# A change to a kernel

A Trainium2 kernel in raw Bass. Each change is traced through the code before it is run; then its result is given, and at the end why.

## The inputs

The reference program's inputs, by name, type and shape:

~~~text
L0_attn_x: float32 [32, 256, 128]
L0_attn_w_qkv: float32 [384, 128]
L0_attn_w_out: float32 [128, 128]
L0_attn_b_out: float32 [128]
L0_attn_random_features: float32 [64, 8]
L0_ffn_wqkv: float32 [2, 128, 1536]
L0_ffn_q_scale: float32 [2, 64]
L0_ffn_k_scale: float32 [2, 64]
L0_ffn_wo: float32 [2, 512, 128]
L0_ffn_ln_g: float32 [2, 128]
L0_ffn_ln_b: float32 [2, 128]
L0_ffn_w1: float32 [2, 128, 682]
L0_ffn_b1: float32 [2, 682]
L0_ffn_w2: float32 [2, 341, 128]
L0_ffn_b2: float32 [2, 128]
~~~

## The kernel

This version passes the check below. Parts that the changes do not touch are left out, as marked.

~~~python
from contextlib import ExitStack
import numpy as np
import concourse.bass as bass
from concourse import mybir
F32 = mybir.dt.float32
BF16 = mybir.dt.bfloat16
ALU = mybir.AluOpType
ACT = mybir.ActivationFunctionType
AX = mybir.AxisListType
P = 128
TPB = 2
ROWS = 257
HEADS_A, DIM_A, FEAT = 16, 8, 64
GH = 8
HEADS, DH, WIN = 8, 64, 64
UH = 4
EPS_LN, EPS_A = 1e-5, 1e-6
MASKED = -2.0 ** 100
# ... lines 19 to 32 left out
def window_masks():
# ... lines 34 to 36 left out
    before = np.where(i > j, MASKED, 0.0)
    odd = np.concatenate([before, own], 1)
    even = np.concatenate([own, before], 1)
    first = np.concatenate([own, np.full((WIN, WIN), MASKED)], 1)
    both = [np.concatenate([first, odd], 0), np.concatenate([even, odd], 0)]
# ... lines 42 to 49 left out
def build(nc, x, w_qkv, w_out, b_out, rf, wqkv, q_scale, k_scale, wo, ln_g, ln_b, w1, b1, w2, b2, out,
          upto=5):
    B, N, D = x.shape
    assert N == TPB * P and D == P
    L, _, QKV = wqkv.shape
    INNER = QKV // 3
# ... lines 56 to 65 left out
    with ExitStack() as ctx:
        def sb(name, shape, dt=F32):
            return ctx.enter_context(nc.sbuf_tensor(name, shape, dt))
        def sem(name):
            return ctx.enter_context(nc.semaphore(name))
        x1_d = nc.dram_tensor("x1_d", [B, N, D], F32, kind="Internal").ap()
        y_d = [nc.dram_tensor(f"y{n}_d", [B, ROWS, D], F32, kind="Internal").ap() for n in range(2 * L)]
        ident = sb("ident", [P, P])
# ... lines 74 to 87 left out
        wo_s = sb("wo_s", [P, L, INNER // P, D])
# ... lines 89 to 97 left out
        bank = [pairs[n // 2][:, 512 * (n % 2):512 * (n % 2) + 512] for n in range(8)]
# ... lines 99 to 107 left out
        def load(eng, dst, src):
            eng.dma_start(dst, src).then_inc(w_in, 16)
            n_w[0] += 16
        block = ctx.enter_context(nc.Block())
        def setup_sync(sp):
# ... lines 113 to 141 left out
            for n in range(2 * L):
                sp.dma_start(y_d[n][:, 0, :], zrow[:, :]).then_inc(zero_out, 16)
        def setup_gpsimd(pool):
            nc.gpsimd.memset(ident[:], 0.0).then_inc(set_c, 1)
# ... lines 146 to 149 left out
        def setup_vector(dve):
# ... lines 151 to 153 left out
            nc.vector.tensor_copy(ident_b[:], ident[:]).then_inc(set_done, 1)
# ... lines 155 to 167 left out
            nc.vector.memset(vt[:], 1.0).then_inc(set_done, 1)
            nc.vector.memset(ve[:], 1.0).then_inc(set_done, 1)
        N_SET = 1 + 4 * L + 4 + 4
        def setup_tensor(pe):
            pe.wait_ge(set_c, 2)
            pe.wait_ge(w_in, n_w[0])
            for c in range(4):
                nc.tensor.transpose(bank[c][:, 0:P], wq_raw[:, c, :], ident[:]).then_inc(set_ps, 1)
        def setup_done(eng):
            eng.wait_ge(set_done, N_SET)
            eng.wait_ge(set_c, 3)
            eng.wait_ge(w_in, n_w[0])
# ... lines 180 to 212 left out
        FT = 2 * TPB
        f_h = sb("f_h", [P, 2, FT, D])
        f_y = sb("f_y", [P, 2, FT, D])
        f_x1 = sb("f_x1", [P, 2, FT, D])
# ... lines 217 to 233 left out
        yt = sb("yt", [P, 2, TPB, D])
        hT = sb("hT", [P, N])
# ... lines 236 to 245 left out
        qrot = sb("qrot", [P, TPB, INNER])
        krot = sb("krot", [P, TPB, INNER])
        qT = sb("qT", [P, TPB, 4, P])
        kT = sb("kT", [P, 4, TPB, P])
        vt = sb("vt", [P, 2, TPB, HEADS, DH + 1])
        ve = sb("ve", [P, 2, HEADS, DH + 1])
        mx = sb("mx", [P, 2, UH])
        nb = sb("nb", [P, 2, UH])
        pr = sb("pr", [P, 2, UH, P])
        pT = sb("pT", [P, 2, UH, P])
# ... lines 256 to 266 stand in the diff
        def until(eng, s, v):
            if isinstance(v, int) and v <= 0:
                return
            eng.wait_ge(s, v)
        def apart(eng):
            eng.sem_inc(passed, 1)
        def inv_std(pool, ve, rs, mv, stats_ready, v, ve_sem, rs_sem):
            until(pool, stats_ready, v)
            apart(pool)
            nc.gpsimd.tensor_scalar(ve, mv, EPS_LN, None, ALU.add).then_inc(ve_sem, 1)
            pool.wait_ge(ve_sem, v)
            nc.gpsimd.tensor_tensor(rs, ve, half_neg[:, 0:ve.shape[-1]], ALU.pow).then_inc(rs_sem, 1)
        def stats(dve, src, st, mv, tiles, st_sem, v, mv_sem):
            for t in range(tiles):
                nc.vector.bn_stats(st[:, t, :], src[:, t, :]).then_inc(st_sem, 1)
# ... lines 282 to 299 left out
        def par_of(i, odd):
            return i % 2 if isinstance(i, int) else int(odd)
        def a_sync(sp, i, ahead, now, behind, odd=True):
# ... lines 303 to 318 left out
        def a_pool(pool, i, ahead, now, behind, odd=True):
# ... lines 320 to 322 left out
            if behind:
                n = i - 1
                inv_std(pool, a_ve2[:], a_rs2[:], a_mv2[:, :, 1], A["mv2"], n + 1, A["ve2"], A["rs2"])
                pool.wait_ge(A["yn"], n + 1)
                pool.wait_ge(A[f"xr_in{1 - p}"], 16 * half_count(n))
                until(pool, A[f"out{1 - p}"], 32 * (half_count(n) - 1))
                nc.gpsimd.tensor_tensor(a_x1[:, 1 - p], a_y2[:], xr[:, 1 - p], ALU.add).then_inc(A["x1"], 1)
                inv_std(pool, a_ve3[:], a_rs3[:], a_mv3[:, :, 1], A["mv3"], n + 1, A["ve3"], A["rs3"])
        def a_act(act, i, ahead, now, behind, odd=True):
# ... lines 332 to 339 left out
            if now:
                act.wait_ge(A["xT_ps"], i + 1)
                nc.scalar.copy(a_xT[:], bank[6][:, 0:N]).then_inc(A["xT"], 1)
# ... lines 343 to 363 left out
            if behind:
                act.wait_ge(A["oT_ps"], n + 1)
                nc.scalar.copy(a_oT[:], bank[6][:, 0:N]).then_inc(A["oT"], 1)
# ... lines 367 to 371 left out
        def a_pe(pe, i, ahead, now, behind, odd=True):
# ... lines 373 to 426 left out
            if behind:
# ... lines 428 to 433 left out
                m.then_inc(A["o_ps"], 1)
                pe.wait_ge(A["o"], n + 1)
                pe.wait_ge(A["v"], i + 1 if now else i)
                for t in range(TPB):
                    m = nc.tensor.transpose(bank[6][:, t * P:(t + 1) * P], a_o[:, t, :], ident[:])
                m.then_inc(A["oT_ps"], 1)
                pe.wait_ge(A["oT"], n + 1)
# ... lines 441 to 443 left out
                m.then_inc(A["w_ps"], 1)
# ... lines 445 to 450 left out
        def a_dve(dve, i, ahead, now, behind, odd=True):
            p = par_of(i, odd)
            n = i - 1
            if ahead:
                dve.wait_ge(A[f"x_in{1 - p}"], 16 * half_count(i + 1))
# ... lines 456 to 465 left out
            if ahead:
                dve.wait_ge(A["rs"], i + 2)
# ... lines 468 to 473 left out
                dve.sem_inc(A["xn"], 1)
            if behind:
                o = bank[7][:, 160:448].rearrange("p (h c) -> p h c", c=9)
                rd = a_rd[:].rearrange("p t h -> p (t h)")
                dve.wait_ge(A["o_ps"], n + 1)
                nc.vector.tensor_scalar(rd, o[:, :, 8], EPS_A, None, ALU.add).then_inc(A["rd"], 1)
# ... lines 480 to 486 left out
                dve.wait_ge(A["w_ps"], n + 1)
                nc.vector.tensor_tensor(a_y[:], bank[6][:, N:2 * N].rearrange("p (t d) -> p t d", d=D),
                                        bout[:].unsqueeze(1).broadcast_to([P, TPB, D]), ALU.add).then_inc(A["y"], 1)
# ... lines 490 to 495 left out
                j.then_inc(A["yn"], 1)
# ... lines 497 to 499 left out
                until(dve, A[f"out{1 - p}"], 32 * (half_count(n) - 1))
                for t in range(TPB):
                    j = normal(a_yo[:, 1 - p], a_x1[:, 1 - p], a_mv3, a_rs3, t)
                j.then_inc(A["yo"], 1)
# ... lines 504 to 510 stand in the diff
                until(sp, T["hT_ps"], 2 * (n - 1))
                for c, row in ((0, 1), (1, 0)):
                    sp.dma_start(hs[:, p, :, 64 * c:64 * c + 64],
                                 y_d[2 * l][bass.ds(i, 1), row:row + N, 64 * c:64 * c + 64].rearrange(
                                     "b (t p) d -> p (b t) d", p=P)).then_inc(T[f"h_in{p}"], 16)
            if behind:
                b = i - 1
                n = l * B + b
# ... lines 519 to 531 stand in the diff
                for t in range(TPB):
                    pool.wait_ge(T["ss"], 2 * n + t + 1)
                    apart(pool)
                    nc.gpsimd.tensor_scalar(ss[:, p, t, :], ss[:, p, t, :], 1e-24, None, ALU.max
                                            ).then_inc(T["ssm"], 1)
                    pool.wait_ge(T["ssm"], 2 * n + t + 1)
# ... lines 538 to 541 left out
                    rotary(nc.gpsimd, pool, qraw[:, t, :], m1q, m2q, qrot[:, t, :], l, 0, t, T["qm"],
                           2 * (2 * n + t + 1), T["qT_ps"], 2 * (n - 1) + t + 1 if not isinstance(n, int) or n else 0,
                           T["qrot"])
        def rotary(on, eng, src, m1, m2, dst, l, a, t, m_sem, m_count, read_sem, read_count, done):
# ... lines 546 to 551 left out
                sin = ltab[:, l, a + 1, t, 32 * c:32 * c + 32].unsqueeze(1).broadcast_to([P, HEADS, DH // 2])
                on.tensor_tensor(d4[:, :, c, :], s4[:, :, 1 - c, :], sin, ALU.mult).then_inc(m_sem, 1)
# ... lines 554 to 560 stand in the diff
            def exps(u):
                act.wait_ge(T["nb"], 4 * n + u + 1)
                until(act, T["pT_ps"], 4 * n + u - 1)
                for j in range(UH):
                    h = 2 * j + u % 2
                    e = nc.scalar.activation(pr[:, u % 2, j, :], bank[u % 2][:, j * P:(j + 1) * P], ACT.Exp,
                                             bias=nb[:, u % 2, j:j + 1], scale=rr[:, 1 - p, u // 2, h:h + 1])
                e.then_inc(T["p"], 1)
            def qk_in(t):
                act.wait_ge(T["q_ps"], 2 * n1 + t + 1)
                until(act, T["qrot"], 2 * (n1 - 1) + t + 1 if not isinstance(n1, int) or n1 else 0)
                nc.scalar.copy(qraw[:, t, :], bank[6 + t][:])
                until(act, T["ss"], 2 * n1 + t)
                nc.scalar.activation(sq[:, 0:INNER], bank[6 + t][:], ACT.Square).then_inc(T["q"], 1)
                act.wait_ge(T["k_ps"], 2 * n1 + t + 1)
                until(act, T["kn"], 2 * (n1 - 1) + t + 1 if not isinstance(n1, int) or n1 else 0)
                nc.scalar.copy(kraw[:, t, :], bank[7 - t][:])
                nc.scalar.activation(sq[:, INNER:], bank[7 - t][:], ACT.Square).then_inc(T["k"], 1)
            def v_in(t):
                act.wait_ge(T["v_ps"], 2 * n1 + t + 1)
                until(act, T["o_ps"], 4 * (n1 - 1))
                v = bank[6 + t][:].rearrange("p (h d) -> p h d", d=DH)
# ... lines 583 to 625 stand in the diff
            def peak(u):
                dve.wait_ge(T["s_ps"], 4 * n + u + 1)
# ... lines 628 to 632 left out
                                               in1=rr[:, 1 - p, u // 2, u % 2:HEADS:2], op0=ALU.mult, op1=ALU.mult
                                               ).then_inc(T["nb"], 1)
# ... lines 635 to 647 stand in the diff
            def squares(t):
                dve.wait_ge(T["k"], 2 * n1 + t + 1)
                nc.vector.tensor_reduce(ss[:, p, t, :], sq[:].rearrange("p (h d) -> p h d", d=DH), AX.X, ALU.add
                                        ).then_inc(T["ss"], 1)
            def keys(t):
                dve.wait_ge(T["rr"], 2 * n1 + t + 1)
                until(dve, T["krot"], 2 * n1 + t)
                nc.vector.tensor_tensor(kn[:].rearrange("p (h d) -> p h d", d=DH),
                                        kraw[:, t, :].rearrange("p (h d) -> p h d", d=DH),
                                        rr[:, p, t, HEADS:].unsqueeze(2).broadcast_to([P, HEADS, DH]), ALU.mult
                                        ).then_inc(T["kn"], 1)
# ... lines 659 to 701 stand in the diff
            def turn(src, t, b, into):
                for j in range(4):
                    m = nc.tensor.transpose(bank[b][:, j * P:(j + 1) * P], src[:, t, j * P:(j + 1) * P], ident[:])
                m.then_inc(into, 1)
            def project(t):
                pe.wait_ge(T["hT"], 2 * n1 + t + 1)
                if t == 0:
                    until(pe, T["k"], 2 * n1)
                else:
                    pe.wait_ge(T["k"], 2 * n1 + 1)
                nc.tensor.matmul(bank[6 + t][:], hT[:, t * P:(t + 1) * P], wqkv_s[:, l, 0:INNER],
                                 start=True, stop=True).then_inc(T["q_ps"], 1)
                until(pe, T["v"], 2 * n1 + t)
                nc.tensor.matmul(bank[7 - t][:], hT[:, t * P:(t + 1) * P], wqkv_s[:, l, INNER:2 * INNER],
                                 start=True, stop=True).then_inc(T["k_ps"], 1)
                pe.wait_ge(T["q"], 2 * n1 + t + 1)
                nc.tensor.matmul(bank[6 + t][:], hT[:, t * P:(t + 1) * P], wqkv_s[:, l, 2 * INNER:],
                                 start=True, stop=True).then_inc(T["v_ps"], 1)
            def scores(u):
                t, b = u // 2, bank[u % 2]
                pe.wait_ge(T["qT"], 2 * n + t + 1)
                pe.wait_ge(T["kT"], 2 * n + t + 1)
                until(pe, T["p"], 4 * n + u - 1)
                nc.tensor.matmul(b[:], ident_b[:], masks[:, t, :], start=True, stop=False, skip_group_check=True)
                for j in range(UH):
                    r, c = 64 * (u % 2), j
                    own = kT[r:r + 64, c, 1 - t, :]
                    for w in range(2):
                        q = qT[r:r + 64, t, c, 64 * w:64 * w + 64]
# ... lines 731 to 733 left out
                        elif t == 0:
                            nc.tensor.matmul(o[:, 0:64], q, own[:, 0:64], start=False, stop=True,
                                             skip_group_check=True)
                        else:
                            both = kT[r:r + 64, c, :, :].rearrange("p t (w k) -> p (t w) k", k=64)[:, 0:4:3, :]
                            nc.tensor.matmul(o, q, both, start=False, stop=True, skip_group_check=True)
# ... lines 740 to 848 stand in the diff
            for k in range(2):
                b = 2 * i + k
                tt = slice(TPB * k, TPB * k + TPB)
                for c, row in ((0, 1), (1, 0)):
                    sp.dma_start(f_h[:, p, tt, 64 * c:64 * c + 64],
                                 y_d[2 * l + 1][bass.ds(b, 1), row:row + N, 64 * c:64 * c + 64].rearrange(
                                     "b (t p) d -> p (b t) d", p=P)).then_inc(G[f"in{p}"], 16)
                sp.dma_start(f_y[:, p, tt, :], y_d[2 * l + 1][bass.ds(b, 1), 1:ROWS, :].rearrange(
                    "b (t p) d -> p (b t) d", p=P)).then_inc(G[f"in{p}"], 16)
                if l == L - 1:
                    sp.dma_start(f_x1[:, p, tt, :], x1_d[bass.ds(b, 1)].rearrange("b (t p) d -> p (b t) d", p=P)
                                 ).then_inc(G[f"in{p}"], 16)
        def f_in_count(l, i):
            return 96 * (M // 2 * l) + (96 if l < L - 1 else 128) * half_count(i)
        def f_store(sp, l, i, odd=False):
            p = par_of(i, odd)
            m = l * M + i
            src, ready = (f_o, "o") if l == L - 1 else (f_yn, "yn")
            until(sp, G[ready], i + 1 if l == L - 1 else m + 1)
            for k in range(2):
                tt = slice(TPB * k, TPB * k + TPB)
                if l == L - 1:
                    dst = out[bass.ds(2 * i + k, 1)]
                else:
                    dst = y_d[2 * l + 2][bass.ds(2 * i + k, 1), 1:ROWS, :]
                sp.dma_start(dst.rearrange("b (t p) d -> p (b t) d", p=P), src[:, p, tt, :]
                             ).then_inc(G[f"out{p}"], 16)
        def f_pool(pool, l, i, odd=False):
            p = par_of(i, odd)
            m = l * M + i
            inv_std(pool, f_ve[:], f_rs[:], f_mv[:, :, 1], G["mv"], m + 1, G["ve"], G["rs"])
            until(pool, G["yn"], m - 1)
            nc.gpsimd.tensor_tensor(f_yb[:, p], f_y[:, p], b2_s[:, l, :].unsqueeze(1).broadcast_to([P, FT, D]),
                                    ALU.add).then_inc(G["yb"], 1)
        def f_pool_end(pool, l, i, odd=False):
            if l == L - 1:
                p = par_of(i, odd)
                inv_std(pool, f_ve2[:], f_rs2[:], f_mv2[:, :, 1], G["mv2"], i + 1, G["ve2"], G["rs2"])
                pool.wait_ge(G["ln"], i + 1)
                until(pool, G[f"out{p}"], 32 * (M // 2 * l) + 32 * (half_count(i) - 1))
                nc.gpsimd.tensor_tensor(f_o[:, p], f_ln[:], f_x1[:, p], ALU.add).then_inc(G["o"], 1)
        def f_act(act, l, i, odd=False):
            m = l * M + i
            for c in range(HC):
                w = HW[c]
                act.wait_ge(G["g_ps"], HC * m + c + 1)
                until(act, G["u"], HC * m + c - 1)
                nc.scalar.activation(f_g[0:w, c % 2, :], bank[2 + c % 2][0:w, :], ACT.Gelu,
                                     bias=b1_s[0:w, l, 1, c:c + 1]).then_inc(G["g"], 1)
        def f_dve_in(dve, l, i, odd=False):
            p = par_of(i, odd)
            m = l * M + i
            dve.wait_ge(G[f"in{p}"], f_in_count(l, i))
            until(dve, G["rs"], m)
            stats(dve, f_h[:, p], f_st, f_mv, FT, G["st"], FT * (m + 1), G["mv"])
            dve.wait_ge(G["rs"], m + 1)
            until(dve, G["hT_ps"], m)
            for t in range(FT):
                j = normal(f_xn, f_h[:, p], f_mv, f_rs, t)
            j.then_inc(G["xn"], 1)
        def f_dve_turned(dve, l, i, odd=False):
            p = par_of(i, odd)
            m = l * M + i
            dve.wait_ge(G["hT_ps"], m + 1)
            until(dve, G["a_ps"], HC * (m - 1))
            nc.vector.tensor_scalar(f_hT[:, p, :], bank[0][:], lngb[:, l, 0:1], lngb[:, l, 1:2], ALU.mult, ALU.add
                                    ).then_inc(G["hT"], 1)
        def f_dve_gate(dve, l, i, odd=False):
            p = par_of(i, odd)
            m = l * M + i
            until(dve, G["w_ps"], m - 1)
            for c in range(HC):
                w = HW[c]
                dve.wait_ge(G["g"], HC * m + c + 1)
                dve.wait_ge(G["a_ps"], HC * m + c + 1)
                nc.vector.scalar_tensor_tensor(out=f_u[0:w, p, c, :], in0=bank[4 + c % 2][0:w, :],
                                               scalar=b1_s[0:w, l, 0, c:c + 1], in1=f_g[0:w, c % 2, :],
                                               op0=ALU.add, op1=ALU.mult).then_inc(G["u"], 1)
        def f_dve_out(dve, l, i, odd=False):
            p = par_of(i, odd)
            m = l * M + i
            dve.wait_ge(G["yb"], m + 1)
            dve.wait_ge(G["w_ps"], m + 1)
# ... lines 932 to 935 left out
            nc.vector.tensor_tensor(f_yn[:, p].rearrange("p t d -> p (t d)"), f_yb[:, p].rearrange("p t d -> p (t d)"),
                                    bank[6 + p][:], ALU.add).then_inc(G["yn"], 1)
            if l == L - 1:
                dve.wait_ge(G["yn"], m + 1)
# ... lines 940 to 946 left out
        def f_pe_turn(pe, l, i, odd=False):
            m = l * M + i
            pe.wait_ge(G["xn"], m + 1)
            until(pe, G["hT"], m)
            for t in range(FT):
                j = nc.tensor.transpose(bank[0][:, t * P:(t + 1) * P], f_xn[:, t, :], ident[:])
            j.then_inc(G["hT_ps"], 1)
        def f_pe_up(pe, l, i, odd=False):
            p = par_of(i, odd)
            m = l * M + i
            pe.wait_ge(G["hT"], m + 1)
            for c in range(HC):
                w = HW[c]
                k = HC * m + c
                until(pe, G["g"], k - 1 if c else k)
                nc.tensor.matmul(bank[2 + c % 2][0:w, :], w1_s[:, l, HID + c * P:HID + c * P + w], f_hT[:, p, :],
                                 start=True, stop=True).then_inc(G["g_ps"], 1)
                until(pe, G["u"], k - 1 if c else k)
                nc.tensor.matmul(bank[4 + c % 2][0:w, :], w1_s[:, l, c * P:c * P + w], f_hT[:, p, :],
                                 start=True, stop=True).then_inc(G["a_ps"], 1)
        def f_pe_down(pe, l, i, odd=False):
            p = par_of(i, odd)
            m = l * M + i
            pe.wait_ge(G["u"], HC * (m + 1))
            until(pe, G["yn"], m - 1)
            for t in range(FT):
                for c in range(HC):
# ... lines 974 to 987 stand in the diff
        def _(sp):
            setup_sync(sp)
            steps(sp, lambda *a, **k: a_sync(sp, *a, **k))
            for p in range(2):
                sp.wait_ge(A[f"out{p}"], 16 * B)
            sp.wait_ge(zero_out, 16 * 2 * L)
# ... lines 994 to 1012 stand in the diff
        @block.gpsimd
        def _(pool):
            setup_gpsimd(pool)
            setup_done(pool)
            steps(pool, lambda *a, **k: a_pool(pool, *a, **k))
            for l in range(L):
# ... lines 1019 to 1029 stand in the diff
            steps(act, lambda *a, **k: a_act(act, *a, **k))
            for l in range(L):
# ... lines 1032 to 1039 stand in the diff
            setup_done(dve)
            steps(dve, lambda *a, **k: a_dve(dve, *a, **k))
            for l in range(L):
# ... lines 1043 to 1057 stand in the diff
            setup_done(pe)
            steps(pe, lambda *a, **k: a_pe(pe, *a, **k))
            for l in range(L):
# ... lines 1061 to 1072 stand in the diff
def kernel(**inputs):
    import numpy as _np
    import concourse.bacc as _bacc
# ... lines 1076 to 1088 left out
~~~

## The check

Each version is built for the chip and then run in the instruction-level simulator with its race detector on. The run must end, and the outputs must be finite and agree with the reference within bounds. A version can fail by a data race, a semaphore race, a deadlock, NaN or inf, wrong values, a read of memory that it has not written, or a refusal by the build. The simulator fills memory that was never written with NaN and refuses most reads of bytes that still belong to an earlier tile. The race detector takes semaphore waits and drains, with what follows from them, as order. Queue order serves between TensorE's matmuls and transposes, except in the row-tile case below; on another engine it does not order a compute instruction's write after an earlier compute instruction's read, whatever the distance. It also counts as data races, when nothing orders them, two engines on one PSUM bank and 32-partition quadrant, reads included; two matmuls from different row tiles of one tiling mode into one bank and quadrant; and two Pool instructions in which different Q7 cores both read or both write the same 16 partitions, the cores being counted from each operand's start partition. A wait on an engine's compute instruction covers its earlier compute instructions. Most reads of SBUF or PSUM bytes last written under another tensor's name are refused, padding included.

## Change 1, to the kernel above

~~~diff
--- before.py
+++ after.py
@@ -256,11 +256,11 @@
         rl = sb("rl", [P, 2, UH])
         ot = sb("ot", [P, TPB, INNER])
         oT = sb("oT", [P, TPB, 4, P])
-        yn = sb("yn", [P, TPB, D])
+        yn = sb("yn", [P, 2, TPB, D])
         T = {k: sem("T_" + k) for k in (
             "h_in0", "h_in1", "y_in0", "y_in1", "hT_ps", "hT", "q_ps", "k_ps", "v_ps", "q", "k", "v", "ss", "rr",
             "kn", "km", "krot", "qm", "qrot", "qT_ps", "qT", "kT_ps", "kT", "s_ps", "mx", "nb", "p", "pT_ps", "pTa",
-            "pTb", "o_ps", "rl", "o", "oT_ps", "oT", "w_ps", "yn", "out", "ssm")}
+            "pTb", "o_ps", "rl", "o", "oT_ps", "oT", "w_ps", "yn", "out0", "out1", "ssm")}
         G = {k: sem("F_" + k) for k in (
             "in0", "in1", "st", "mv", "ve", "rs", "xn", "hT_ps", "hT", "g_ps", "a_ps", "g", "u", "yb", "w_ps", "yn",
             "st2", "mv2", "ve2", "rs2", "ln", "o", "out0", "out1")}
@@ -504,7 +504,7 @@
         def half_count(n):
             return n // 2 + 1
         MASK_FIRST = True
-        def t_sync(sp, l, i, now, behind, odd=True):
+        def t_sync(sp, l, i, now, behind, tail, odd=True):
             p = par_of(i, odd)
             if now:
                 n = l * B + i
@@ -519,13 +519,13 @@
                 until(sp, T["yn"], 2 * (n - 1))
                 sp.dma_start(yt[:, 1 - p], y_d[2 * l][bass.ds(b, 1), 1:ROWS, :].rearrange(
                     "b (t p) d -> p (b t) d", p=P)).then_inc(T[f"y_in{1 - p}"], 16)
-        def t_store(sp, l, i, odd=True):
-            b = i - 1
-            n = l * B + b
-            sp.wait_ge(T["yn"], 2 * (n + 1))
-            sp.dma_start(y_d[2 * l + 1][bass.ds(b, 1), 1:ROWS, :].rearrange("b (t p) d -> p (b t) d", p=P), yn[:]
-                         ).then_inc(T["out"], 16)
-        def t_pool(pool, l, i, now, behind, odd=True):
+            if tail:
+                b = i - 2
+                n = l * B + b
+                sp.wait_ge(T["yn"], 2 * (n + 1))
+                sp.dma_start(y_d[2 * l + 1][bass.ds(b, 1), 1:ROWS, :].rearrange("b (t p) d -> p (b t) d", p=P),
+                             yn[:, p]).then_inc(T[f"out{p}"], 16)
+        def t_pool(pool, l, i, now, behind, tail, odd=True):
             p = par_of(i, odd)
             if now:
                 n = l * B + i
@@ -554,7 +554,7 @@
             eng.wait_ge(m_sem, m_count)
             until(eng, read_sem, read_count)
             on.tensor_tensor(dst, m1[:], m2[:], ALU.add).then_inc(done, 1)
-        def t_act(act, l, i, now, behind, odd=True):
+        def t_act(act, l, i, now, behind, tail, odd=True):
             p = par_of(i, odd)
             n1 = l * B + i
             n = n1 - 1
@@ -583,43 +583,44 @@
                 nc.scalar.copy(vt[:, p, t, :, 0:DH], v)
                 r = 64 * (1 - t)
                 nc.scalar.copy(ve[r:r + 64, p, :, 0:DH], v[r:r + 64]).then_inc(T["v"], 1)
-            if behind:
-                for t in range(TPB):
-                    act.wait_ge(T["qT_ps"], 2 * n + t + 1)
-                    nc.scalar.copy(qT[:, t].rearrange("p j n -> p (j n)"), bank[2][:]).then_inc(T["qT"], 1)
+            def turned_q(t):
+                act.wait_ge(T["qT_ps"], 2 * n + t + 1)
+                nc.scalar.copy(qT[:, t].rearrange("p j n -> p (j n)"), bank[2][:]).then_inc(T["qT"], 1)
+            def turned_p(u):
+                act.wait_ge(T["pT_ps"], 4 * n + u + 1)
+                until(act, T["o_ps"], 4 * n + u - 1)
+                nc.scalar.copy(pT[:, 1].rearrange("p j n -> p (j n)"), bank[3][:]).then_inc(T["pTb"], 1)
+            def turned_o(k, t):
+                act.wait_ge(T["oT_ps"], 2 * k + t + 1)
+                nc.scalar.copy(oT[:, t].rearrange("p j n -> p (j n)"), bank[2][:]).then_inc(T["oT"], 1)
             if now:
                 for t in range(TPB):
                     act.wait_ge(T["hT_ps"], 2 * n1 + t + 1)
                     until(act, T["v_ps"], 2 * n1 - 1 + t)
                     nc.scalar.copy(hT[:, t * P:(t + 1) * P], bank[2 + t][:, 0:P]).then_inc(T["hT"], 1)
             if behind:
+                turned_q(0)
+            if now:
+                qk_in(0)
+                v_in(0)
+            if tail:
+                turned_o(n - 1, 1)
+            if behind:
                 exps(0)
-            if now:
-                qk_in(0)
-            if behind:
                 exps(1)
-            if now:
-                v_in(0)
+                turned_q(1)
+            if now:
+                qk_in(1)
+            if behind:
+                turned_p(1)
+            if now:
+                v_in(1)
             if behind:
                 exps(2)
-                act.wait_ge(T["pT_ps"], 4 * n + 2)
-                until(act, T["o_ps"], 4 * n)
-                nc.scalar.copy(pT[:, 1].rearrange("p j n -> p (j n)"), bank[3][:]).then_inc(T["pTb"], 1)
-            if now:
-                qk_in(1)
-            if behind:
+                turned_o(n, 0)
                 exps(3)
-            if now:
-                v_in(1)
-            if behind:
-                act.wait_ge(T["oT_ps"], 2 * n + 1)
-                nc.scalar.copy(oT[:, 0].rearrange("p j n -> p (j n)"), bank[3][:]).then_inc(T["oT"], 1)
-                act.wait_ge(T["pT_ps"], 4 * n + 4)
-                act.wait_ge(T["o_ps"], 4 * n + 2)
-                nc.scalar.copy(pT[:, 1].rearrange("p j n -> p (j n)"), bank[2][:]).then_inc(T["pTb"], 1)
-                act.wait_ge(T["oT_ps"], 2 * n + 2)
-                nc.scalar.copy(oT[:, 1].rearrange("p j n -> p (j n)"), bank[2][:]).then_inc(T["oT"], 1)
-        def t_dve(dve, l, i, now, behind, odd=True):
+                turned_p(3)
+        def t_dve(dve, l, i, now, behind, tail, odd=True):
             p = par_of(i, odd)
             n1 = l * B + i
             n = n1 - 1
@@ -635,13 +636,14 @@
             def turned(u):
                 dve.wait_ge(T["pT_ps"], 4 * n + u + 1)
                 until(dve, T["o_ps"], 4 * n + u - 1)
-                nc.vector.tensor_copy(pT[:, 0].rearrange("p j n -> p (j n)"), bank[2][:]).then_inc(T["pTa"], 1)
-            def divide(u):
+                nc.vector.tensor_copy(pT[:, 0].rearrange("p j n -> p (j n)"), bank[2 + u // 2][:]
+                                      ).then_inc(T["pTa"], 1)
+            def divide(k, u):
                 o = bank[4 + u % 2][:, 0:UH * (DH + 1)].rearrange("p (j d) -> p j d", d=DH + 1)
-                dve.wait_ge(T["o_ps"], 4 * n + u + 1)
+                dve.wait_ge(T["o_ps"], 4 * k + u + 1)
                 nc.vector.reciprocal(rl[:, u % 2, :], o[:, :, DH]).then_inc(T["rl"], 1)
-                dve.wait_ge(T["rl"], 4 * n + u + 1)
-                until(dve, T["oT_ps"], 2 * (n - 1) + u // 2 + 1)
+                dve.wait_ge(T["rl"], 4 * k + u + 1)
+                until(dve, T["oT_ps"], 2 * (k - 1) + u // 2 + 1)
                 nc.vector.tensor_tensor(ot[:, u // 2].rearrange("p (j c d) -> p j c d", c=2, d=DH)[:, :, u % 2, :],
                                         o[:, :, 0:DH], rl[:, u % 2, :].unsqueeze(2).broadcast_to([P, UH, DH]),
                                         ALU.mult).then_inc(T["o"], 1)
@@ -659,43 +661,46 @@
                 dve.wait_ge(T["kn"], 2 * n1 + t + 1)
                 rotary(nc.vector, dve, kn[:], m1k, m2k, krot[:, t, :], l, 2, t, T["km"], 2 * (2 * n1 + t + 1),
                        T["kT_ps"], 2 * (n1 - 1) + t + 1 if not isinstance(n1, int) or n1 else 0, T["krot"])
-            def residual(t):
+            def residual(k, t, q):
                 if t == 0:
-                    dve.wait_ge(T[f"y_in{1 - p}"], 16 * half_count(n))
-                    until(dve, T["out"], 16 * n)
-                dve.wait_ge(T["w_ps"], 2 * n + t + 1)
-                nc.vector.tensor_tensor(yn[:, t, :], yt[:, 1 - p, t, :], bank[3][:, 0:D], ALU.add
+                    dve.wait_ge(T[f"y_in{q}"], 16 * half_count(k))
+                    until(dve, T[f"out{q}"], 16 * (half_count(k) - 1))
+                dve.wait_ge(T["w_ps"], 2 * k + t + 1)
+                nc.vector.tensor_tensor(yn[:, q, t, :], yt[:, q, t, :], bank[2 + t][:, 0:D], ALU.add
                                         ).then_inc(T["yn"], 1)
-            if behind:
-                for t in range(TPB):
-                    dve.wait_ge(T["kT_ps"], 2 * n + t + 1)
-                    nc.vector.tensor_copy(kT[:, :, 1 - t, :], bank[3][:].rearrange("p (j n) -> p j n", n=P)
-                                          ).then_inc(T["kT"], 1)
+            def turned_k(t):
+                dve.wait_ge(T["kT_ps"], 2 * n + t + 1)
+                nc.vector.tensor_copy(kT[:, :, 1 - t, :], bank[3][:].rearrange("p (j n) -> p j n", n=P)
+                                      ).then_inc(T["kT"], 1)
+            if tail:
+                divide(n - 1, 3)
+            if behind:
+                turned_k(0)
                 peak(0)
+            if tail:
+                residual(n - 1, 1, p)
+            if now:
+                squares(0)
+            if behind:
                 peak(1)
+                turned_k(1)
                 turned(0)
             if now:
-                squares(0)
+                keys(0)
+            if behind:
+                divide(n, 0)
+            if now:
+                squares(1)
             if behind:
                 peak(2)
-            if now:
-                keys(0)
-            if behind:
-                divide(0)
+                divide(n, 1)
                 peak(3)
                 turned(2)
-                divide(1)
-            if now:
-                squares(1)
-            if behind:
-                divide(2)
-                residual(0)
+                residual(n, 0, 1 - p)
+                divide(n, 2)
             if now:
                 keys(1)
-            if behind:
-                divide(3)
-                residual(1)
-        def t_pe(pe, l, i, now, behind, odd=True):
+        def t_pe(pe, l, i, now, behind, tail, odd=True):
             p = par_of(i, odd)
             n1 = l * B + i
             n = n1 - 1
@@ -740,109 +745,124 @@
                 m.then_inc(T["s_ps"], 1)
             def turn_p(u):
                 pe.wait_ge(T["p"], 4 * n + u + 1)
-                b = (2, 3, 2, 2)[u]
                 if u == 0:
-                    pe.wait_ge(T["hT"], 2 * n1 + 1 if now else 2 * n1)
+                    pe.wait_ge(T["qT"], 2 * n + 2)
                 elif u == 1:
-                    pe.wait_ge(T["hT"], 2 * n1 + 2 if now else 2 * n1)
+                    pe.wait_ge(T["kT"], 2 * n + 2)
                 elif u == 2:
-                    pe.wait_ge(T["pTa"], 2 * n + 1)
+                    pe.wait_ge(T["pTb"], 2 * n + 1)
                 else:
                     pe.wait_ge(T["pTa"], 2 * n + 2)
                 for j in range(UH):
-                    m = nc.tensor.transpose(bank[b][:, j * P:(j + 1) * P], pr[:, u % 2, j, :], ident[:])
+                    m = nc.tensor.transpose(bank[2 + (u > 0)][:, j * P:(j + 1) * P], pr[:, u % 2, j, :], ident[:])
                 m.then_inc(T["pT_ps"], 1)
-            def weigh(u):
+            def weigh(k, u, q):
                 t, b = u // 2, bank[4 + u % 2]
-                pe.wait_ge(T["pTb" if u % 2 else "pTa"], 2 * n + u // 2 + 1)
-                pe.wait_ge(T["v"], 2 * n + 2)
-                until(pe, T["o"], 4 * n + u - 1)
+                pe.wait_ge(T["pTb" if u % 2 else "pTa"], 2 * k + u // 2 + 1)
+                pe.wait_ge(T["v"], 2 * k + 2)
+                until(pe, T["o"], 4 * k + u - 1)
                 apart(pe)
                 for j in range(UH):
                     h = 2 * j + u % 2
                     o = b[:, j * (DH + 1):(j + 1) * (DH + 1)]
                     if t == 0:
-                        nc.tensor.matmul(o[0:64], pT[0:64, u % 2, j, 0:64], vt[0:64, 1 - p, 0, h, :],
+                        nc.tensor.matmul(o[0:64], pT[0:64, u % 2, j, 0:64], vt[0:64, q, 0, h, :],
                                          start=True, stop=True)
                     else:
-                        nc.tensor.matmul(o[0:64], pT[:, u % 2, j, 0:64], ve[:, 1 - p, h, :], start=True, stop=True)
-                    m = nc.tensor.matmul(o[64:128], pT[:, u % 2, j, 64:128], vt[:, 1 - p, t, h, :],
+                        nc.tensor.matmul(o[0:64], pT[:, u % 2, j, 0:64], ve[:, q, h, :], start=True, stop=True)
+                    m = nc.tensor.matmul(o[64:128], pT[:, u % 2, j, 64:128], vt[:, q, t, h, :],
                                          start=True, stop=True)
                 m.then_inc(T["o_ps"], 1)
-            def turn_o(t):
-                pe.wait_ge(T["o"], 4 * n + 2 * t + 2)
+            def turn_o(k, t):
+                pe.wait_ge(T["o"], 4 * k + 2 * t + 2)
                 if t == 0:
-                    pe.wait_ge(T["pTb"], 2 * n + 1)
+                    pe.wait_ge(T["pTa"], 2 * k + 1)
+                elif behind:
+                    pe.wait_ge(T["qT"], 2 * n + 1)
                 else:
-                    pe.wait_ge(T["pTb"], 2 * n + 2)
-                turn(ot, t, 3 - t, T["oT_ps"])
-            def out_project(t):
-                pe.wait_ge(T["oT"], 2 * n + t + 1)
+                    pe.wait_ge(T["yn"], 2 * k + 1)
+                turn(ot, t, 2, T["oT_ps"])
+            def out_project(k, t):
+                pe.wait_ge(T["oT"], 2 * k + t + 1)
                 if t == 1:
-                    pe.wait_ge(T["yn"], 2 * n + 1)
+                    if behind:
+                        pe.wait_ge(T["kT"], 2 * n + 1)
+                    else:
+                        pe.wait_ge(T["pTb"], 2 * k + 2)
                 for c in range(4):
-                    m = nc.tensor.matmul(bank[3][:, 0:D], oT[:, t, c, :], wo_s[:, l, c, :],
+                    m = nc.tensor.matmul(bank[2 + t][:, 0:D], oT[:, t, c, :], wo_s[:, l, c, :],
                                          start=(c == 0), stop=(c == 3))
                 m.then_inc(T["w_ps"], 1)
-            if behind:
-                for t in range(TPB):
-                    pe.wait_ge(T["qrot"], 2 * n + t + 1)
-                    if t == 0:
-                        until(pe, T["oT"], 2 * n)
-                    else:
-                        pe.wait_ge(T["qT"], 2 * n + 1)
-                    turn(qrot, t, 2, T["qT_ps"])
-                    pe.wait_ge(T["krot"], 2 * n + t + 1)
-                    if t == 0:
-                        until(pe, T["yn"], 2 * n)
-                    else:
-                        pe.wait_ge(T["kT"], 2 * n + 1)
-                    turn(krot, t, 3, T["kT_ps"])
+            def turn_qk(t):
+                pe.wait_ge(T["qrot"], 2 * n + t + 1)
+                if t == 0 and now:
+                    pe.wait_ge(T["hT"], 2 * n1 + 2)
+                elif t == 0:
+                    pe.wait_ge(T["yn"], 2 * n - 1)
+                    pe.wait_ge(T["pTb"], 2 * n)
+                elif tail:
+                    pe.wait_ge(T["yn"], 2 * n)
+                else:
+                    pe.wait_ge(T["qT"], 2 * n + 1)
+                    pe.wait_ge(T["kT"], 2 * n + 1)
+                turn(qrot, t, 2, T["qT_ps"])
+                pe.wait_ge(T["krot"], 2 * n + t + 1)
+                turn(krot, t, 3, T["kT_ps"])
             if now:
                 pe.wait_ge(T[f"h_in{p}"], 32 * half_count(n1))
-                for t in range(TPB):
-                    if t == 0:
-                        until(pe, T["qT"], 2 * n1)
-                    else:
-                        until(pe, T["kT"], 2 * n1)
+                if behind:
+                    until(pe, T["yn"], 2 * n - 1)
+                    until(pe, T["pTb"], 2 * n)
+                else:
+                    until(pe, T["yn"], 2 * n1)
+                for t in range(TPB):
                     nc.tensor.transpose(bank[2 + t][:, 0:P], hs[:, p, t, :], ident[:]).then_inc(T["hT_ps"], 1)
+            if tail:
+                weigh(n - 1, 3, p)
+            if behind:
+                turn_qk(0)
+            if now:
+                project(0)
+            if tail:
+                turn_o(n - 1, 1)
             if behind:
                 scores(0)
-            if now:
-                project(0)
+            if tail:
+                out_project(n - 1, 1)
             if behind:
                 scores(1)
+                turn_qk(1)
+            if now:
+                project(1)
+            if behind:
                 turn_p(0)
+                turn_p(1)
+                weigh(n, 0, 1 - p)
                 scores(2)
-                turn_p(1)
-                weigh(0)
-            if now:
-                project(1)
-            if behind:
+                weigh(n, 1, 1 - p)
+                turn_o(n, 0)
                 scores(3)
                 turn_p(2)
-                weigh(1)
-                turn_o(0)
+                out_project(n, 0)
+                weigh(n, 2, 1 - p)
                 turn_p(3)
-                weigh(2)
-                out_project(0)
-                weigh(3)
-                turn_o(1)
-                out_project(1)
         def t_steps(eng, step):
-            step(0, True, False)
-            step(1, True, True)
-            step(2, True, True)
+            step(0, True, False, False)
+            step(1, True, True, False)
+            step(2, True, True, True)
             with eng.Fori(3, B - 2, 2) as i:
-                step(i, True, True)
-                step(i + 1, True, True, odd=False)
-            step(B - 1, True, True)
-            step(B, False, True)
+                step(i, True, True, True)
+                step(i + 1, True, True, True, odd=False)
+            step(B - 1, True, True, True)
+            step(B, False, True, True)
+            step(B + 1, False, False, True)
         M = B // 2
         def f_sync(sp, l, i, odd=False, load_next=True):
             p = par_of(i, odd)
             m = l * M + i
             until(sp, G["xn"], 1 * (m - 1))
+            if not isinstance(m, int):
+                apart(sp)
             until(sp, G["yb"], 1 * (m - 1))
             if l == L - 1:
                 until(sp, G["o"], i - 1)
@@ -974,14 +994,24 @@
                     j = nc.tensor.matmul(bank[6 + p][:, t * P:(t + 1) * P], f_u[0:HW[c], p, c, t * P:(t + 1) * P],
                                          w2_s[0:HW[c], l, c, :], start=(c == 0), stop=(c == HC - 1))
             j.then_inc(G["w_ps"], 1)
-        def in_loop(eng, first, body, last):
-            first()
-            body(1, True)
-            body(2, False)
-            with eng.Fori(3, M - 2, 2) as i:
-                body(i, True)
-                body(i + 1, False)
-            last()
+        def f_steps(eng, load, up, turn, down, normalise=None):
+            def step(i, odd):
+                def part(f, d):
+                    k = i + d
+                    if f and not (isinstance(k, int) and not 0 <= k < M):
+                        f(k, odd=odd ^ (d % 2 == 1))
+                part(load, 3)
+                part(up, 0)
+                part(turn, 1)
+                part(down, -1)
+                part(normalise, 2)
+            for i in range(-3, 3):
+                step(i, i % 2 == 1)
+            with eng.Fori(3, M - 4, 2) as i:
+                step(i, True)
+                step(i + 1, False)
+            for i in range(M - 3, M + 1):
+                step(i, i % 2 == 1)
         def phase(eng, k):
             eng.wait_ge(phase_end, k)
         @block.sync
@@ -994,19 +1024,12 @@
             sp.sem_inc(phase_end, 1)
             for l in range(L):
                 phase(sp, 2 * l + 1)
-                def t_step(i, now, behind, odd=True):
-                    t_sync(sp, l, i, now, behind, odd)
-                    if behind:
-                        t_store(sp, l, i, odd)
-                t_steps(sp, t_step)
-                sp.wait_ge(T["out"], 16 * B * (l + 1))
+                t_steps(sp, lambda *a, **k: t_sync(sp, l, *a, **k))
+                for p in range(2):
+                    sp.wait_ge(T[f"out{p}"], 8 * B * (l + 1))
                 sp.sem_inc(phase_end, 1)
                 phase(sp, 2 * l + 2)
-                def both(i, odd=False):
-                    f_sync(sp, l, i + 1, not odd)
-                    f_store(sp, l, i, odd)
-                in_loop(sp, lambda: (f_sync(sp, l, 0), f_sync(sp, l, 1), f_store(sp, l, 0)), both,
-                        lambda: f_store(sp, l, M - 1))
+                f_steps(sp, lambda i, **k: f_sync(sp, l, i, **k), None, None, lambda i, **k: f_store(sp, l, i, **k))
                 for p in range(2):
                     sp.wait_ge(G[f"out{p}"], 32 * (M // 2) * (l + 1))
                 sp.sem_inc(phase_end, 1)
@@ -1019,11 +1042,8 @@
                 phase(pool, 2 * l + 1)
                 t_steps(pool, lambda *a, **k: t_pool(pool, l, *a, **k))
                 phase(pool, 2 * l + 2)
-                def both(i, odd=False):
-                    f_pool(pool, l, i + 1, not odd)
-                    f_pool_end(pool, l, i, odd)
-                in_loop(pool, lambda: (f_pool(pool, l, 0), f_pool(pool, l, 1), f_pool_end(pool, l, 0)), both,
-                        lambda: f_pool_end(pool, l, M - 1))
+                f_steps(pool, None, None, None, lambda i, **k: f_pool_end(pool, l, i, **k),
+                        lambda i, **k: f_pool(pool, l, i, **k))
         @block.scalar
         def _(act):
             setup_done(act)
@@ -1032,8 +1052,7 @@
                 phase(act, 2 * l + 1)
                 t_steps(act, lambda *a, **k: t_act(act, l, *a, **k))
                 phase(act, 2 * l + 2)
-                in_loop(act, lambda: f_act(act, l, 0), lambda i, odd: f_act(act, l, i, odd),
-                        lambda: f_act(act, l, M - 1))
+                f_steps(act, None, lambda i, **k: f_act(act, l, i, **k), None, None)
         @block.vector
         def _(dve):
             setup_vector(dve)
@@ -1043,15 +1062,9 @@
                 phase(dve, 2 * l + 1)
                 t_steps(dve, lambda *a, **k: t_dve(dve, l, *a, **k))
                 phase(dve, 2 * l + 2)
-                def both(i, odd=False, ahead=True):
-                    if ahead:
-                        f_dve_in(dve, l, i + 1, not odd)
-                    f_dve_gate(dve, l, i, odd)
-                    if ahead:
-                        f_dve_turned(dve, l, i + 1, not odd)
-                    f_dve_out(dve, l, i, odd)
-                in_loop(dve, lambda: (f_dve_in(dve, l, 0), f_dve_turned(dve, l, 0), both(0)), both,
-                        lambda: both(M - 1, True, ahead=False))
+                f_steps(dve, None, lambda i, **k: f_dve_gate(dve, l, i, **k),
+                        lambda i, **k: f_dve_turned(dve, l, i, **k), lambda i, **k: f_dve_out(dve, l, i, **k),
+                        lambda i, **k: f_dve_in(dve, l, i, **k))
         @block.tensor
         def _(pe):
             setup_tensor(pe)
@@ -1061,12 +1074,8 @@
                 phase(pe, 2 * l + 1)
                 t_steps(pe, lambda *a, **k: t_pe(pe, l, *a, **k))
                 phase(pe, 2 * l + 2)
-                def both(i, odd=False, ahead=True):
-                    f_pe_up(pe, l, i, odd)
-                    if ahead:
-                        f_pe_turn(pe, l, i + 1, not odd)
-                    f_pe_down(pe, l, i, odd)
-                in_loop(pe, lambda: (f_pe_turn(pe, l, 0), both(0)), both, lambda: both(M - 1, True, ahead=False))
+                f_steps(pe, None, lambda i, **k: f_pe_up(pe, l, i, **k), lambda i, **k: f_pe_turn(pe, l, i, **k),
+                        lambda i, **k: f_pe_down(pe, l, i, **k))
 _INS = ["L0_attn_x", "L0_attn_w_qkv", "L0_attn_w_out", "L0_attn_b_out", "L0_attn_random_features", "L0_ffn_wqkv",
         "L0_ffn_q_scale", "L0_ffn_k_scale", "L0_ffn_wo", "L0_ffn_ln_g", "L0_ffn_ln_b", "L0_ffn_w1", "L0_ffn_b1",
         "L0_ffn_w2", "L0_ffn_b2"]
~~~

### Trace

1. The diff in order.
 - `yn` doubles to `[P, 2, TPB, D]`; semaphore `out` becomes `out0`/`out1`.
 - `t_sync` takes the store as a `tail` part for batch i-2.
 - `t_act`: banks 2 and 3 are evacuated by `turned_q`, `turned_p` and `turned_o`, in a new order.
 - `t_dve`: `turned` reads bank 2 + u//2; `divide(k,u)`, `residual(k,t,q)` and `turned_k` are reordered; tail parts handle n-1.
 - `t_pe`: `turn_p` uses bank 2 for u=0, else bank 3; `turn_o` uses bank 2; `out_project` uses bank 2+t; the waits change.
 - `t_steps` gains step B+1.
 - `f_sync` gains an `apart`; `in_loop` becomes `f_steps` with a deeper skew.

2. Growth of `yn`: 2·128·4 = 1 KiB per partition. The total cannot be formed. One more semaphore is added.

3. PE order in a full step: hT0 (bank 2), hT1 (bank 3), weigh(n-1,3), q0 (2), k0 (3), project(0), turn_o(n-1,1) (2), scores 0, out_project(n-1,1) (3), scores 1, q1 (2), k1 (3), project(1), p0 (2), p1 (3), weigh 0, scores 2, weigh 1, turn_o(n,0) (2), scores 3, p2 (3), out_project(n,0) (2), weigh 2, p3 (3).

4. Bank 2 chain: is each write after the previous reader?
 - hT0 waits yn ≥ 2n-1, which is residual(n-1,0), the reader of out_project(n-1,0).
 - q0 waits hT 2n1+2, covering the ACT copy of hT0.
 - turn_o(n-1,1) waits qT 2n+1, the copy of q0.
 - q1 waits yn 2n, residual(n-1,1). That reads bank 3; for bank 2 the reader is oT(n-1,1), and out_project(n-1,1) already waited oT 2(n-1)+2 on PE.
 - p0 waits qT 2n+2. turn_o(n,0) waits pTa 2n+1. out_project(n,0) waits oT 2n+1. The chain closes.

5. Bank 3 chain: hT1 waits pTb 2n, the copy of p3 of n-1. k0 follows the hT wait. out_project(n-1,1) waits kT 2n+1. k1 follows yn 2n. p1 waits kT 2n+2. p2 waits pTb 2n+1. p3 waits pTa 2n+2. These close too. The readers' engines, ACT and DVE, never hold one bank together.

6. Does any cycle form? Take a middle step.
 - ACT: hT0, hT1, q0 copy, qk_in(0), v_in(0), oT(n-1,1), exps 0, 1, q1 copy, qk_in(1), turned_p(1), v_in(1), exps 2, turned_o(n,0), exps 3, turned_p(3).
 - DVE: divide(n-1,3), k0, peak 0, residual(n-1,1), squares(0), peak 1, k1, turned(0), keys(0), divide 0, squares(1), peak 2, divide 1, peak 3, turned(2), residual(n,0), divide 2, keys(1).
 - PE project(0): q needs hT and k ≥ 2n1. The k matmul in bank 7 needs v 2n1, last step. v needs q, which ACT gives in qk_in(0).
 - qk_in(0) needs `ss` 2n1 (last squares) and qrot of n1-1, t=0, from Pool in the last step. kraw waits kn of n1-1, t=0. All earlier.
 - ACT oT(n-1,1) needs turn_o, which needs o 4n (divide(n-1,3), first on DVE) and qT. Good.
 - v_in(0) waits o_ps 4(n1-1) = 4n, meaning weigh(n-1,3), which PE issued before project(0). Good.

7. Second half. exps 0 needs nb from peak 0, which needs scores 0. residual(n-1,1) needs w_ps, which needs oT and kT 2n+1 (k0, earlier on DVE). Good. squares(0) needs k, early on ACT. peak 1 needs scores 1, which waits p ≥ 4n. k1 needs PE turn_qk(1), which waits krot 2n+2 from keys(1) of last step and qrot. turned(0) needs p0, which follows project(1): project(1)'s v matmul needs q from qk_in(1), and its k matmul at bank 6 waits v 2n1+1. qk_in(1) waits ss 2n1+1 (squares(0), before peak 1) and qrot, kn of the last step, then k. It closes before turned_p(1), which needs p1: p1 needs kT 2n+2, ahead on DVE.
 - exps 2 needs peak 2 and scores 2, after weigh 0 (pTa from turned(0)). DVE before peak 2: keys(0) needs rr from Pool, squares(1) needs ACT qk_in(1), divide 0 needs weigh 0. weigh 0 waits o ≥ 4n-1, divide(n-1,2), last step. Good.
 - peak 2 to divide 1 to peak 3: weigh 1 follows scores 2 and needs pTb from turned_p(1), o 4n. ACT v_in(1) needs only v_ps. scores 2 waits p 4n+1. exps 2 waits pT_ps 4n+1. Good.
 - turned_o(n,0) needs o 4n+2, divide 1. Scores 3 waits p 4n+2. exps 3 needs peak 3. turned(2) needs p2: p 4n+3, pTb. turned_p(3) waits o_ps 4n+2 and p3, which follows out_project(n,0) and weigh 2. residual(n,0) needs out_project. divide 2 follows. No cycle.

8. Single-slot SBUF, across the skew.
 - `pT[:,1]` of u=3 is read by weigh(n-1,3) next step; the next write, turned_p(1), waits o_ps 4n. Closed.
 - `ot[:,1]`: divide(n,2) waits oT_ps 2(n-1)+2; divide(n-1,3) the same form. Closed.
 - `oT[:,1]`: rewritten by turned_o(n-1,1), whose previous reader is out_project(n-2,1). ACT waits oT_ps 2(n-1)+2, a PE increment after that matmul. Closed.
 - `vt`/`ve`: weigh(n-1,3) reads slot p while v_in writes slot p in the same step, with n1 = n-1+2. v_in waits o_ps 4n. Closed on both t.
 - `rl[:,1]`: divide(n-1,3) writes then divide(n,1); same engine, write after read. divide(n,1) waits o_ps 4n+2, whose weigh 1 waited o 4n, the reading multiply. For u=0 similarly o 4n-1. Closed.

9. `qT` is written by turned_q(0) early. It is `[P, TPB,...]`, readers scores 0,1 of the previous n; qT_ps of PE comes after them. `kT[:,:,1-t]` likewise: turned_k(0) writes slot 1 and waits kT_ps after scores 3. But scores with t==0 reads `own` = slot 1 only; t=1 reads both. k1 writes slot 0 after scores 0/1, whose reads of slot 1 are disjoint. Closed. The `pe.wait_ge` for kT in scores(0) is 2n+1, given by turned_k(0).

10. `yn` slots: t_sync tail i-2 has parity p. residual(n-1,1,p): batch i-2, slot p; residual(n,0,1-p): batch i-1. `out{q}` 16·(half_count(k)-1): for k even within layer 0, k//2 stores earlier. For l=1, n = B+b, and with B even half_count counts on. Final 8·B·(l+1) is right. `yt` slot p: the load for b=i-1 writes slot 1-p and waits yn 2(n-1), i.e. batch n-2 finished. SP order at step i: load waits yn 2(n-1), before tail waits yn 2(n-1). No lag fault. hs waits hT_ps 2(n-1) likewise.

11. Edges. Step B: behind and tail, no `now`: q0 waits yn 2n-1 and pTb 2n, in place of hT. Step B+1: n = l·B+B; divide(n-1,3), turn_o(n-1,1) with k=n-1 waits yn 2k+1, the reader of bank 2. out_project waits pTb 2k+2. ACT turned_o follows. Step 1: n=l·B, no tail: q1 waits qT and kT. `now` at step 0 waits yn 2n1, with l=1 everything done. Step 1, l=0: yn -1 skipped; hT0/hT1 of batch 1 overwrite banks 2, 3 after step 0's hT copies, and PE passed project(1) waiting hT. Closed.

12. Are exps safe on `pr`? exps(u) waits pT_ps 4n+u-1; transposes of u-2. Closed. `sq` K half: ACT square K for t follows `ss` through the Q wait. Banks 6, 7: project(0) k matmul in bank 7 waits v; project(0) q matmul in bank 6 waits k ≥ 2n1, the k copy from bank 6 of last t=1. Bank 7 v copy is covered by v 2n1. Fine.

13. `f_steps`: step i does load i+3, up i, turn i+1, down i-1, normalise i+2. On DVE: gate i, turned i+1, out i-1, in i+2. On PE: up i, turn i+1, down i-1. f_pe_down(i-1) waits u HC·i, already. f_u slot p: gate i waits w_ps m-1, down i-2. Bank 6+p: yn m-1. f_dve_in(i+2) waits hT_ps i+2, i.e. turn i+1, same PE step. f_hT slot: turned i+1 waits a_ps HC·i, ups through i-1; but g_ps before a_ps on PE covers. Fine. Turn i+1 needs xn i+2 from the previous step.

14. Pool per step: f_pool_end(i-1), then f_pool(i+2). f_pool(m) for m=i+2 waits yn ≥ m-1 = i+1, out of batch i. DVE out(i) comes in step i+1, after f_dve_in(i+2) in step i. f_dve_in(i+2) needs rs from Pool's inv_std, which precedes the yn wait in the same f_pool. So Pool lags a step but does not stop DVE there: out(i) needs yb i+1, done. Then f_pool_end(i) in step i+1 follows, needing mv2. In step i+1, DVE in(i+3) needs rs after Pool: f_pool(i+2) finish by yn i+1, out(i), which precedes in(i+3) on DVE. For the last layer DVE out(i) needs rs2 from f_pool_end(i), which comes after f_pool(i+2); that waits yn, incremented before rs2 is wanted. Closed.

15. SP: load j=i+3 waits xn j-1 = i+2, yb, and o ≥ j-1, then store i-1. `until(G["o"], i-1)` with j: needs o for batch j-2 = i+1, from f_pool_end(i+1). Pool f_pool_end(i+1) runs in its step i+2 and waits `out{p}` ≥ 32·(half_count-1), batch i-1's store. SP's store of i-1 comes after load i+3 in the same step. So at SP step i, load i+3 waits for o of i+1, which waits for the store of i-1, which SP has not issued. Slots: `f_o` has two slots, i+1 and i-1 share parity. Try i=1, l=L-1: load(4) waits o ≥ 3 (batches 0, 1, 2). f_pool_end(2) waits out0 ≥ base + 32·(half_count(2)-1) = base+32: store(0). SP store(0) is `down` in step 1, after `load` in the same step. `part(load, 3)` is first. Cycle.

16. Recheck of the count: f_sync(4) has `until(sp, G["o"], i - 1)` = o ≥ 3; the f_x1 slot for batch 4 is batch 2's, so this is its true reader. f_pool_end(2) increments o to 3 only after `until(pool, G["out0"], ... + 32)`. half_count(2)=2, so the term is 32, from store(0) with two DMAs of 16. SP is in order and stands in load(4). The other layers have a similar test: yn slot for l<L-1; load(4) waits xn 3, yb 3, no o. yb 3 needs yn 1, out(0), whose out wait for f_yn is in lines left out, and is for batch ≥2 anyway. So only the last layer shows the cycle.

17. Forecast: the transformer half holds, its riskiest access being bank 2 across turn_o and out_project, closed by the qT and oT waits. In the last layer of the feed-forward half, SP waits in load(4) for `o` ≥ 3, Pool waits in f_pool_end(2) for `out0`, and the store sits behind SP's wait. This holds on every schedule if M > 4, which the loop from 3 to M-4 implies. A hang is expected.

Verdict before the run: it deadlocks (chance of passing: 4 in 100).

### Result

The version deadlocked.

~~~text
DeadlockException: Deadlock detected!
simulate(): machine quiescent with 10 timeline(s) still parked — deadlock:
  Core 0: DVE waits for SP, SP waits for PL, PL waits for DVE.
  The program has branches, so an instruction said to be still to come may never run.
  Core 0: DVE is stuck at I-4835 (EventSemaphore, just before kernel.py:281): F_in0 (Sem193) is 896 and must be >= 1024. SP I-610 (DMACopy, kernel.py:873) would add 16, but SP is stuck at it; 23 more instructions would add to it.
  Core 0: SP is stuck at I-610 (DMACopy, kernel.py:873): F_o (Sem214) is 0 and must be >= 1. PL I-1456 (TensorTensor, kernel.py:909) would add 1, but comes 8 instructions after I-1443, where PL is stuck; 7 more instructions would add to it.
  Core 0: PL is stuck at I-1443 (EventSemaphore, just before kernel.py:276): F_mv (Sem196) is 18 and must be >= 19. DVE I-4845 (BNStatsAggregate, kernel.py:285) would add 1, but comes 9 instructions after I-4835, where DVE is stuck; 5 more instructions would add to it.
  Core 0: ACT is stuck at I-2851 (Activation, kernel.py:916): F_u (Sem205) is 51 and must be >= 52. DVE I-4855 (TensorScalarPtr, kernel.py:944) would add 1, but comes 16 instructions after I-4835, where DVE is stuck; 20 more instructions would add to it.
  Core 0: PE is stuck at I-8458 (Matmult, kernel.py:985): F_u (Sem205) is 51 and must be >= 52. DVE I-4855 (TensorScalarPtr, kernel.py:944) would add 1, but comes 16 instructions after I-4835, where DVE is stuck; 20 more instructions would add to it.
~~~

## Trying a fix

The last layer stops before load(4). SP, in load(2) of `f_sync`, waits for `F_o` >= 1, batch 0's `f_pool_end`. `f_steps` runs that at step 1, but `f_pool(2)` at step 0, where Pool waits for `F_mv` >= 19 (M = 16, m = 18). DVE's `f_dve_in(2)` needs `F_in0` = 768 + 2·128 = 1024 and has 896, so load(2) is missing and the circle closes. The new skew normalises batch j before `f_pool_end(j-2)` frees its `f_x1` slot. Merely storing before loading would leave this. A repair has to take the `f_x1` load out of the normalising input. `f_store(i)` already waits for `o` >= i + 1, so it can fetch batch i + 2, counted on its own semaphores; batches 0 and 1 are fetched by `f_sync`.

~~~diff
--- before.py
+++ after.py
@@ -264,5 +264,5 @@
         G = {k: sem("F_" + k) for k in (
             "in0", "in1", "st", "mv", "ve", "rs", "xn", "hT_ps", "hT", "g_ps", "a_ps", "g", "u", "yb", "w_ps", "yn",
-            "st2", "mv2", "ve2", "rs2", "ln", "o", "out0", "out1")}
+            "st2", "mv2", "ve2", "rs2", "ln", "o", "out0", "out1", "x1_in0", "x1_in1")}
         def until(eng, s, v):
             if isinstance(v, int) and v <= 0:
@@ -858,4 +858,9 @@
             step(B + 1, False, False, True)
         M = B // 2
+        def f_residual_in(sp, i, p):
+            for k in range(2):
+                tt = slice(TPB * k, TPB * k + TPB)
+                sp.dma_start(f_x1[:, p, tt, :], x1_d[bass.ds(2 * i + k, 1)].rearrange(
+                    "b (t p) d -> p (b t) d", p=P)).then_inc(G[f"x1_in{p}"], 16)
         def f_sync(sp, l, i, odd=False, load_next=True):
             p = par_of(i, odd)
@@ -865,6 +870,6 @@
                 apart(sp)
             until(sp, G["yb"], 1 * (m - 1))
-            if l == L - 1:
-                until(sp, G["o"], i - 1)
+            if l == L - 1 and isinstance(i, int) and i < 2:
+                f_residual_in(sp, i, p)
             for k in range(2):
                 b = 2 * i + k
@@ -876,9 +881,6 @@
                 sp.dma_start(f_y[:, p, tt, :], y_d[2 * l + 1][bass.ds(b, 1), 1:ROWS, :].rearrange(
                     "b (t p) d -> p (b t) d", p=P)).then_inc(G[f"in{p}"], 16)
-                if l == L - 1:
-                    sp.dma_start(f_x1[:, p, tt, :], x1_d[bass.ds(b, 1)].rearrange("b (t p) d -> p (b t) d", p=P)
-                                 ).then_inc(G[f"in{p}"], 16)
         def f_in_count(l, i):
-            return 96 * (M // 2 * l) + (96 if l < L - 1 else 128) * half_count(i)
+            return 96 * (M // 2 * l) + 96 * half_count(i)
         def f_store(sp, l, i, odd=False):
             p = par_of(i, odd)
@@ -894,4 +896,6 @@
                 sp.dma_start(dst.rearrange("b (t p) d -> p (b t) d", p=P), src[:, p, tt, :]
                              ).then_inc(G[f"out{p}"], 16)
+            if l == L - 1 and not (isinstance(i, int) and i + 2 >= M):
+                f_residual_in(sp, i + 2, p)
         def f_pool(pool, l, i, odd=False):
             p = par_of(i, odd)
@@ -906,4 +910,5 @@
                 inv_std(pool, f_ve2[:], f_rs2[:], f_mv2[:, :, 1], G["mv2"], i + 1, G["ve2"], G["rs2"])
                 pool.wait_ge(G["ln"], i + 1)
+                pool.wait_ge(G[f"x1_in{p}"], 32 * half_count(i))
                 until(pool, G[f"out{p}"], 32 * (M // 2 * l) + 32 * (half_count(i) - 1))
                 nc.gpsimd.tensor_tensor(f_o[:, p], f_ln[:], f_x1[:, p], ALU.add).then_inc(G["o"], 1)
~~~

load(j) now waits only for `xn` and `yb`, both produced without batch j. `f_pool_end(k)` needs the residual issued at the end of `f_store(k-2)`, two SP steps before its own, so no circle remains. Each fetch adds 32, and six loads per batch give 96. Two semaphores are added and no SBUF. The `o` wait orders slot reuse and the next increments. Left are wait limits in the dynamic loop and last-layer races in left-out `f_dve_out` lines, which the hang could have hidden. Chance of passing: 83 in 100.

The patched version passed the check.

The pass confirms that the circle through load(2) is gone; the patched version was not run on a chip. It is a cure: `f_o` and `f_x1` keep two slots, and each slot's reader is still waited for. It keeps the `f_steps` skew, but from batch 2 on it fetches `f_x1` two steps before its use, not with the three-step load. The try's "A repair has to take the `f_x1` load out of the normalising input" is too strong: a third slot of `f_x1`, with the `o` wait loosened by one batch, would also open the circle through load(2) (not run). No hunk was tested alone.

## Why change 1 failed

The rule comes from the code: a load that waits to reuse a slot must not feed work that Pool does before it frees the slot. Before the change, `in_loop` put `f_pool_end(0)` before `f_pool(2)` and `f_store(0)` before load(2). A chip would hang too (not run): these are real semaphore waits, and the Trainium skill's page on debugging hangs lists unsatisfiable waits as a cause.

The trace in hindsight. The outcome was reached through another cycle than the one that fired. Step 15 found the right line, `until(sp, G["o"], i - 1)`, but tested only load(4).

Step 17 is false where it says "SP waits in load(4) for `o` ≥ 3, Pool waits in f_pool_end(2) for `out0`": SP stopped in load(2), Pool in `f_pool(2)`. Step 16's "stands in load(4)" is false for the same reason.

Step 14's "Closed" left out that `f_dve_in(2)` needs load(2), which needs `f_pool_end(0)`.

Step 10's "before tail waits yn 2(n-1)" is false: with the load's n, the tail waits 2n; harmless.

The load(4) cycle stands in the failing code but was never reached; the patched version lacks it, since its loads no longer wait for `o`. Both transformer halves ran to the end without a report.

To carry over. When a software pipeline's load is moved further ahead, start with the first load whose buffer-reuse wait is positive and check that the awaited increment needs neither that load nor anything the loading engine issues after the wait. Follow every engine's program order, and check the later loads too: here load(2) fails by the first condition and load(4) by the second.
